# A change to a kernel

A Trainium2 kernel in Tile. Each change is traced through the code before it is run; then its result is given, and at the end why.

## The inputs

From the reference program:

~~~python
kernel_name = 'mk_flamingo_gated_d2_seqx_r8_79eb75'
~~~

The reference program's inputs, by name, type and shape:

~~~text
x: float32 [16, 128, 256]
ctx_2048: float32 [16, 128, 256]
g_xattn: float32 [2]
g_ffn: float32 [2]
L0_xattn_ssm_kernel: float32 [16, 256]
L0_xattn_D: float32 [16]
L0_ffn_w12: float32 [8, 256, 256]
L0_ffn_w3: float32 [8, 256, 128]
L0_ffn_router_w: float32 [8, 256]
L0_ffn_expert_bias: float32 [8]
L0_ffn_sw1: float32 [1024, 256]
L0_ffn_sw2: float32 [1024, 256]
L0_ffn_sw3: float32 [256, 1024]
L1_ffn_Wr: float32 [32, 256]
L1_ffn_br: float32 [32]
L1_ffn_W1: float32 [32, 128, 256]
L1_ffn_W2: float32 [32, 256, 128]
L1_ffn_Ws1: float32 [256, 256]
L1_ffn_Ws2: float32 [256, 256]
~~~

## The kernel

This version passes the check below. Parts that the changes do not touch are left out, as marked.

~~~python
from contextlib import ExitStack
import numpy as np
import concourse.bass as bass
import concourse.tile as tile
from concourse import mybir
from concourse._compat import with_exitstack
from concourse.masks import make_causal_mask, make_identity
F32 = mybir.dt.float32
I32 = mybir.dt.int32
BF16 = mybir.dt.bfloat16
U32 = mybir.dt.uint32
AF = mybir.ActivationFunctionType
ALU = mybir.AluOpType
AX = mybir.AxisListType
P = 128
B = 16
D = 256
KC = D // P
EPS = 1e-5
BIG = 3.0e38
CHUNKS = [(0, 4), (4, 8), (8, 12), (12, 14), (14, 16)]
CH = 4
TOK = CH * P
SSM_H, SSM_I = 16, 8
HALF = B // 2
WARM = 22
E0, SH0, TOPK0 = 8, 8, 2
PARTS0 = [(0, 8), (8, 16)]
NT0 = 8 * TOPK0 + E0 - 1
W0_ROW = 3 * D
E1, SH1, TOPK1, G1 = 32, 2, 6, 8
W0_END = 3 * 4096
NT1 = B * TOPK1 + E1 - 1
ROW = D + 2 * TOPK1
GROUPS = [(0, 4), (4, 8), (8, 12), (12, 14), (14, 15), (15, 16)]
GRP = 6
SURE = 114
FEW = 3
W1_ROW = KC * P + D
W1_END = E1 * W1_ROW
NH, HD = 16, 16
@with_exitstack
def flamingo(ctx: ExitStack, tc: tile.TileContext, a: dict, out: bass.AP):
    nc = tc.nc
    V, S, G, T = nc.vector, nc.scalar, nc.gpsimd, nc.tensor
    base = ctx.enter_context(tc.tile_pool(name="base", bufs=1))
    wpool = ctx.enter_context(tc.tile_pool(name="weights", bufs=1))
    small = ctx.enter_context(tc.tile_pool(name="small", bufs=2))
    dram = ctx.enter_context(tc.tile_pool(name="dram", bufs=1, space=bass.MemoryType.DRAM))
    banks = []
    def bank(tag, name, bufs):
        return banks[-1].tile([P, 512], F32, tag=tag, name=name, bufs=bufs)
    x_all = base.tile([P, B, D], F32, tag="x", name="x")
    xs = [x_all[:, b, :] for b in range(B)]
    def row(name, n):
        t = base.tile([P, n], F32, tag=name, name=name)
        nc.sync.dma_start(out=t, in_=bass.AP(tensor=a[name].tensor, offset=0, ap=[[0, P], [1, n]]))
        return t
    ws = base.tile([P, SH1, W1_ROW], F32, tag="ws", name="ws")
    taps_s = ws[:SSM_H, 0, : P + D]
    d_col = ws[:SSM_H, 0, P + D : P + D + 1]
    nc.scalar.dma_start(out=taps_s, in_=a["ssm_rev"])
    nc.scalar.dma_start(out=d_col, in_=bass.AP(tensor=a["L0_xattn_D"].tensor, offset=0, ap=[[1, SSM_H], [1, 1]]))
    ident = base.tile([P, P], F32, tag="ident", name="ident")
    make_identity(nc, ident)
    causal = base.tile([P, P], F32, tag="causal", name="causal")
    make_causal_mask(nc, causal, mask_val=BIG)
    causal_b = base.tile([P, P], BF16, tag="causal_b", name="causal_b")
    V.tensor_copy(causal_b, causal)
    ident_b = base.tile([P, P], BF16, tag="ident_b", name="ident_b")
    V.tensor_copy(ident_b, ident)
    io_i = base.tile([P, E1], I32, tag="io_i", name="io_i")
    G.iota(io_i, pattern=[[1, E1]], base=0, channel_multiplier=0)
    io_f = base.tile([P, E1], F32, tag="io_f", name="io_f")
    V.tensor_copy(io_f, io_i)
    before_me = base.tile([P, P], BF16, tag="before_me", name="before_me")
# ... lines 77 to 80 left out
    ones_b = base.tile([P, P], BF16, tag="ones_b", name="ones_b")
    V.memset(ones_b, 1.0)
    cum = [base.tile([P, E1], BF16, tag="cum0", name="cum_start")]
    V.memset(cum[0], 0.0)
    pi = base.tile([P, 1], I32, tag="pi", name="pi")
    G.iota(pi, pattern=[[0, 1]], base=0, channel_multiplier=1)
    pf = base.tile([P, 1], F32, tag="pf", name="pf")
    V.tensor_copy(pf, pi)
    V.tensor_scalar_mul(pf, pf, float(P))
    aside_i = base.tile([P, NT1], I32, tag="aside_i", name="aside_i")
    G.iota(aside_i, pattern=[[P, NT1]], base=0, channel_multiplier=1)
    aside = base.tile([P, NT1], F32, tag="aside", name="aside")
    V.tensor_copy(aside, aside_i)
    places_i = base.tile([P, B, TOPK1], I32, tag="places_i", name="places_i")
    G.iota(places_i, pattern=[[P * TOPK1, B], [1, TOPK1]], base=NT1 * P, channel_multiplier=TOPK1)
    places = base.tile([P, B, TOPK1], F32, tag="places", name="places")
    V.tensor_copy(places, places_i)
    gates = base.tile([P, B, TOPK1], F32, tag="gates", name="gates")
    gates0 = base.tile([P, B, TOPK0], F32, tag="gates0", name="gates0")
    places0 = base.tile([P, B, TOPK0], U32, tag="places0", name="places0")
    zeros_b = base.tile([P, P], BF16, tag="zeros_b", name="zeros_b")
    V.memset(zeros_b, 0.0)
    zrow = base.tile([P, E1], F32, tag="zrow", name="zrow")
    V.memset(zrow, 0.0)
    sent = dram.tile([NT1 * P, ROW], F32, tag="sent", name="sent")
    sent0 = [dram.tile([NT0 * P, D], F32, tag=f"sent0_{i}", name=f"sent0_{i}") for i in range(2)]
    parts0 = [dram.tile([NT0 * P, D], F32, tag=f"parts0_{i}", name=f"parts0_{i}") for i in range(2)]
    parts = dram.tile([(NT1 + B * TOPK1) * P, D], F32, tag="parts", name="parts")
    keys = [base.tile([P, KC, 2, P], F32, tag=f"keys{i}", name=f"keys{i}") for i in range(3)]
    for k in keys:
        G.memset(k, 0.0)
    zero = keys[2].rearrange("p c m t -> p (c m t)")[:, :ROW]
    vals = [base.tile([P, NH, 32], F32, tag=f"vals{i}", name=f"vals{i}") for i in range(2)]
    for v in vals:
# ... lines 115 to 117 left out
    for name, n in [("full", E1), ("shift", E1), ("used", 1)]:
        state[name] = base.tile([P, n], F32, tag=f"{name}0", name=f"{name}_start")
        V.memset(state[name], 0.0)
    owners = base.tile([P, len(GROUPS)], F32, tag="owners", name="owners")
    def follow(ins, other, reason):
        tc.add_manual_dep(
            ins.ins,
            other.ins.name,
            mybir.DependencyInfo(mybir.DependencyClass.Sync, mybir.DependencyReason.DATA),
            reason=reason,
        )
    def queue(ins, other):
        tc.add_manual_dep(
            ins.ins,
            other.ins.name,
            mybir.DependencyInfo(mybir.DependencyClass.NoSync, mybir.DependencyReason.SCHED_ONLY),
            reason="the order on an engine",
        )
    def stats(tiles, label, keep=False, behind=None):
        n = len(tiles)
        def new(pool, name, shape):
            if keep:
                return base.tile(shape, F32, tag=f"{name}_{label}", name=f"{name}_{label}")
            return small.tile(shape, F32, tag=name, name=f"{name}_{label}", bufs=3)
        st = small.tile([P, n, 6], F32, tag="st", name=f"st_{label}", bufs=3)
        mv = new(small, "mv", [P, n, 2])
        rs = new(small, "rs", [P, n])
        for i, b in enumerate(tiles):
            ins = V.bn_stats(out=st[:, i, :], in_=xs[b])
            if behind is not None:
# ... lines 148 to 153 left out
    def down_from_end(t):
        return t.rearrange("p (c t) -> p c t", c=KC)[:, :, ::-1]
    def turned(pool, tiles, mv, rs, dst, label, keep=None, scale=1.0, reverse=False):
        n = len(tiles)
        for i in range(0, n, 2):
            tp = bank("tr", f"tp_{label}_{i}", 2)
            m = min(2, n - i)
            for k in range(m):
                if keep is None:
                    xn = pool.tile([P, D], F32, tag="xn", name=f"xn_{label}_{i + k}", bufs=3)
                else:
                    xn = keep(i + k)
                src, to = xs[tiles[i + k]], xn
                if reverse:
                    src, to = down_from_end(src), xn.rearrange("p (c t) -> p c t", c=KC)
# ... lines 169 to 174 left out
    def columns(xT, n):
        return lambda j: xT[:, :, 2 * j * P : min(2 * j + 2, n) * P].rearrange("p c (k t) -> p k c t", t=P)
    with (
        tc.tile_pool(name="conv", bufs=2) as cv,
        tc.tile_pool(name="conv_psum", bufs=2, space=bass.MemoryType.PSUM) as cv_psum,
    ):
        banks.append(cv_psum)
        cT = [cv.tile([P, KC, HALF, P], F32, tag=f"cT{i}", name=f"cT{i}", bufs=1) for i in range(2)]
        V.tensor_tensor(taps_s[:, D - 1 : D], taps_s[:, D - 1 : D], d_col, ALU.add)
        taps = dram.tile([SSM_H, P + D], F32, tag="taps", name="taps")
        nc.scalar.dma_start(out=taps, in_=taps_s)
        toe = [cv.tile([P, 4, D], F32, tag=f"toe{i}", name=f"toe{i}", bufs=1) for i in range(SSM_H // 4)]
        warm = cv_psum.tile([P, KC * TOK], F32, tag="y", name="warm", bufs=3)
        for _ in range(WARM):
            T.matmul(
                warm[:, :TOK].rearrange("p (h t) -> p h t", t=P),
                lhsT=zeros_b,
                rhs=zeros_b.unsqueeze(1).to_broadcast([P, 4, P]),
                start=True,
                stop=True,
            )
        def load_half(i):
            loads = []
            for b in range(i * HALF, (i + 1) * HALF, HALF // 2):
                some = slice(b, b + HALF // 2)
                src = a["x"][some].rearrange("b p d -> p b d")
                loads.append(nc.sync.dma_start(out=x_all[:, some, :], in_=src))
            src = a["ctxT"][:, :, i * HALF : (i + 1) * HALF, :].rearrange("c p b t -> p c (b t)")
            loads.append(nc.sync.dma_start(out=cT[i].rearrange("p c b t -> p c (b t)"), in_=src))
            return loads
        load_half(0)
        toe_loads = []
        for i in range(SSM_H // 4):
            at = taps[4 * i, :]
            ins = nc.sync.dma_start(
                out=toe[i], in_=bass.AP(tensor=at.tensor, offset=at.offset, ap=[[1, P], [P + D, 4], [1, D]])
            )
            toe_loads.append(ins)
        for load in load_half(1):
            follow(load, toe_loads[0], "the first taps are needed first")
        tg_x, tg_f = row("g_xattn", 2), row("g_ffn", 2)
        bias0 = row("L0_ffn_expert_bias", E0)
        br1 = row("L1_ffn_br", E1)
        rw0 = base.tile([P, KC, E0], F32, tag="rw0", name="rw0")
        nc.sync.dma_start(out=rw0, in_=a["rw0"])
        rw1 = base.tile([P, KC, E1], F32, tag="rw1", name="rw1")
        nc.sync.dma_start(out=rw1, in_=a["rw1"])
        wts = wpool.tile([P, W1_END], F32, tag="w", name="wts")
        by_expert = wts.rearrange("p (e n) -> p e n", n=W1_ROW)
        wB = wts[:, : KC * 2 * SH0 * P].rearrange("p (c k n) -> p c k n", c=KC, k=2)
        nc.sync.dma_start(out=wB[:, :, 0], in_=a["sw1"])
        nc.sync.dma_start(out=wB[:, :, 1], in_=a["sw2"])
        at = KC * 2 * SH0 * P
        wC = wts[:, at : at + SH0 * D].rearrange("p (b n) -> p b n", n=D)
        nc.sync.dma_start(out=wC, in_=a["sw3"])
        A0 = at + SH0 * D
        wA = wts[:, A0:W0_END].rearrange("p (e n) -> p e n", n=W0_ROW)
        for kc in range(KC):
            nc.sync.dma_start(out=wA[:, :, kc * D : (kc + 1) * D], in_=a["w12"][:, kc])
        nc.sync.dma_start(out=wA[:, :, KC * D :], in_=a["w3"])
        for i in range(2):
            nc.sync.dma_start(
                out=sent0[i].rearrange("(p n) d -> p n d", n=NT0),
                in_=zero[:, :D].unsqueeze(1).to_broadcast([P, NT0, D]),
            )
        for kc in range(KC):
            nc.sync.dma_start(out=ws[:, :, kc * P : (kc + 1) * P], in_=a["Ws1"][:, kc])
        nc.sync.dma_start(out=ws[:, :, KC * P :], in_=a["Ws2"])
        nc.sync.dma_start(
            out=sent.rearrange("(p n) d -> p n d", n=NT1), in_=zero.unsqueeze(1).to_broadcast([P, NT1, ROW])
        )
        def load_w1(e0, e1):
            for kc in range(KC):
                nc.sync.dma_start(out=by_expert[:, e0:e1, kc * P : (kc + 1) * P], in_=a["W1"][:, kc, e0:e1, :])
            nc.sync.dma_start(out=by_expert[:, e0:e1, KC * P :], in_=a["W2"][:, e0:e1, :])
        load_w1(W0_END // W1_ROW, E1)
        def prepare(i, behind=None):
            qT = cv.tile([P, KC, HALF, P], F32, tag="qT", name=f"qT{i}")
            tiles = list(range(i * HALF, (i + 1) * HALF))
            turned(
                cv,
                tiles,
                *stats(tiles, f"conv{i}", behind=behind),
                lambda j: qT[:, :, 2 * j : 2 * j + 2, :].rearrange("p c k t -> p k c t"),
                f"conv{i}",
                reverse=True,
            )
            return qT
        def convolve(i, qT, between):
            n = KC * HALF
            full = [P, n, SSM_I, SSM_I]
            q, c = (t.rearrange("p k b t -> p (k b) t") for t in (qT, cT[i]))
            for h in range(SSM_H):
                if h in between:
                    between[h](last)
                hs = slice(h * SSM_I, (h + 1) * SSM_I)
                kv = cv.tile([P, n, SSM_I, SSM_I], F32, tag="kv", name=f"kv{i}_{h}", bufs=2)
                G.tensor_tensor(
                    kv, c[:, :, hs].unsqueeze(3).to_broadcast(full), c[:, :, hs].unsqueeze(2).to_broadcast(full), ALU.mult
                )
                t = toe[h // 4][:, h % 4]
                y = cv_psum.tile([P, KC * TOK], F32, tag="y", name=f"y{i}_{h}", bufs=3)
                for lb in range(KC):
                    for kc in range(lb + 1):
# ... lines 279 to 286 left out
                pr = cv.tile(full, F32, tag="pr", name=f"pr{i}_{h}", bufs=2)
                last = V.tensor_tensor(
                    pr,
                    y.rearrange("p (b i j) -> p b j i", b=n, i=SSM_I),
                    q[:, :, hs].unsqueeze(2).to_broadcast(full),
                    ALU.mult,
                )
# ... lines 294 to 301 left out
        def meanwhile(last):
            S.activation(tg_x, tg_x, AF.Tanh)
            S.activation(tg_f, tg_f, AF.Tanh)
            V.tensor_scalar_mul(tg_h, tg_f[:, 0:1], 0.5)
            qTs.append(prepare(1, last))
        tg_h = base.tile([P, 1], F32, tag="tg_h", name="tg_h")
# ... lines 308 to 310 left out
    banks.append(ctx.enter_context(tc.tile_pool(name="psum", bufs=2, space=bass.MemoryType.PSUM)))
    work = ctx.enter_context(tc.tile_pool(name="work", bufs=2))
    BIGS = 4
    def chunk_T(c, label, scale=1.0, norm=None):
        xT = work.tile([P, KC, TOK], F32, tag="xT", name=f"xT_{label}{c}", bufs=4)
        tiles = list(range(*CHUNKS[c]))
        mv, rs = norm or stats(tiles, f"{label}{c}")
        turned(work, tiles, mv, rs, columns(xT, len(tiles)), f"{label}{c}", scale=scale)
        return xT
    def router(xT, n, rw, ne, label):
        lg = bank("tr", f"lg_{label}", 2)
        for t in range(n):
            for kc in range(KC):
                T.matmul(
                    lg[:, t * ne : (t + 1) * ne],
                    lhsT=xT[:, kc, t * P : (t + 1) * P],
                    rhs=rw[:, kc, :],
                    start=(kc == 0),
                    stop=(kc == KC - 1),
                )
        return lg[:, : n * ne].rearrange("p (t e) -> p t e", t=n)
    def top_mask(score, nt, n, k, label, full=False):
        m8 = small.tile([P, nt, 8], F32, tag="m8", name=f"m8_{label}")
        i8 = small.tile([P, nt, 8], U32, tag="i8", name=f"i8_{label}")
# ... lines 335 to 337 left out
        f8 = small.tile([P, nt, 8], F32, tag="f8", name=f"f8_{label}")
        V.tensor_copy(f8, i8)
        eq = small.tile([P, nt, k, n], F32, tag=f"eq{n}_{k}", name=f"eq_{label}", bufs=1)
        mask = small.tile([P, nt, n], F32, tag=f"mask{n}", name=f"mask_{label}")
        V.tensor_tensor(
            eq,
            io_f[:, :n].unsqueeze(1).unsqueeze(1).to_broadcast([P, nt, k, n]),
            f8[:, :, :k].unsqueeze(3).to_broadcast([P, nt, k, n]),
            ALU.is_equal,
        )
# ... lines 348 to 350 left out
    def paced(ins):
        if pace:
            follow(ins, pace[-1], "rows leave in step with the layer beside them")
    def silu_gate(a_ps, b_ps, out, n, label):
        s = work.tile([P, TOK], F32, tag="act", name=f"silu_{label}", bufs=4)[:, :n]
        S.activation(s, a_ps, AF.Tanh, scale=0.5)
        V.scalar_tensor_tensor(s, s, 1.0, a_ps, ALU.add, ALU.mult)
        pace.append(V.tensor_tensor(out, s, b_ps, ALU.mult))
    def sigmoid(lg, add, shape, label):
        s = small.tile(shape, F32, tag=f"s{shape[2]}", name=f"s_{label}")
        if add is not None:
            V.tensor_tensor(s, lg, add, ALU.add)
            lg = s
        S.activation(s, lg, AF.Exp, scale=-1.0)
        V.tensor_scalar_add(s, s, 1.0)
        V.reciprocal(s, s)
        return s
    def choose0(xT, c, masks, eqs):
        b0, b1 = CHUNKS[c]
        n = b1 - b0
        shape = [P, n, E0]
        s = sigmoid(router(xT, n, rw0, E0, f"r0_{c}"), None, shape, f"r0_{c}")
        sel = small.tile(shape, F32, tag="sel0", name=f"sel0_{c}")
        V.tensor_tensor(sel, s, bias0.unsqueeze(1).to_broadcast(shape), ALU.add)
        _, _, eq, mask = top_mask(sel, n, E0, TOPK0, f"e0_{c}", full=True)
        at = slice(b0 % HALF, b0 % HALF + n)
        V.tensor_copy(masks[:, at, :], mask)
        V.tensor_copy(eqs[:, at], eq)
        V.tensor_tensor(eq, eq, s.unsqueeze(2).to_broadcast([P, n, TOPK0, E0]), ALU.mult)
        w = small.tile([P, n, TOPK0], F32, tag="w0", name=f"w_r0_{c}")
        V.tensor_reduce(w, eq, AX.X, ALU.add)
        den = small.tile([P, n], F32, tag="den", name=f"den_r0_{c}", bufs=3)
        V.tensor_reduce(den, w, AX.X, ALU.add)
        V.tensor_scalar_add(den, den, 1e-9)
        V.reciprocal(den, den)
        V.tensor_scalar(den, den, tg_h, None, ALU.mult)
        V.tensor_tensor(gates0[:, b0:b1, :], w, den.unsqueeze(2).to_broadcast([P, n, TOPK0]), ALU.mult)
    def place0(i, masks, eqs):
        shape = [P, HALF, E0]
        cum0 = small.tile([P, HALF + 1, E0], BF16, tag="cum0", name=f"cum0_{i}", bufs=1)
        V.memset(cum0[:, 0, :], 0.0)
        for t in range(HALF):
            V.tensor_tensor(cum0[:, t + 1, :], cum0[:, t, :], masks[:, t, :], ALU.add)
        ps = bank("tr", f"pos0_{i}", 2)
        n = HALF * E0
        T.matmul(ps[:, :n], lhsT=before_me, rhs=masks.rearrange("p t e -> p (t e)"), start=True, stop=False)
        T.matmul(
            ps[:, :n], lhsT=ones_b, rhs=cum0[:, :HALF, :].rearrange("p t e -> p (t e)"), start=False, stop=True
        )
        T.matmul(ps[:, n : n + E0], lhsT=ones_b, rhs=cum0[:, HALF, :], start=True, stop=True)
        up_i = small.tile([P, E0], I32, tag="up_i0", name=f"up_i0_{i}", bufs=1)
        V.tensor_scalar_add(up_i, ps[:, n : n + E0], float(P - 1))
        V.tensor_single_scalar(up_i, up_i, -P, op=ALU.bitwise_and)
        full = small.tile([P, E0], F32, tag="full0_", name=f"full0_{i}", bufs=1)
        V.tensor_copy(full, up_i)
        end = small.tile([P, E0], F32, tag="end0", name=f"end0_{i}", bufs=1)
        V.tensor_tensor_scan(end, full, zrow[:, :E0], 0.0, ALU.add, ALU.add)
        over = small.tile([P, E0], F32, tag="over0", name=f"over0_{i}", bufs=1)
        V.tensor_scalar(over, end, pf, None, ALU.is_le)
        own = small.tile([P, 1], F32, tag="own0", name=f"own0_{i}", bufs=1)
        V.tensor_reduce(own, over, AX.X, ALU.add)
        V.tensor_single_scalar(own, own, float(E0 - 1), op=ALU.min)
        V.tensor_tensor(full, end, full, ALU.subtract)
        slot = small.tile(shape, F32, tag="slot0", name=f"slot0_{i}", bufs=1)
        V.tensor_tensor(
            slot, ps[:, :n].rearrange("p (t e) -> p t e", t=HALF), full.unsqueeze(1).to_broadcast(shape), ALU.add
        )
        V.tensor_tensor(eqs, eqs, slot.unsqueeze(2).to_broadcast([P, HALF, TOPK0, E0]), ALU.mult)
        dst = small.tile([P, HALF, TOPK0], F32, tag="dst0", name=f"dst0_{i}", bufs=1)
        V.tensor_reduce(dst, eqs, AX.X, ALU.add)
        b0, b1 = PARTS0[i]
        V.tensor_copy(places0[:, b0:b1, :], dst)
        ps = bank("tr", f"table0_{i}", 2)
        T.matmul(ps[:, :P], lhsT=own.to_broadcast([P, P]), rhs=ident, start=True, stop=True)
        table = base.tile([P, NT0], I32, tag=f"table0_{i}", name=f"table0_{i}")
        V.tensor_scalar(table, ps[:, :NT0], float(W0_ROW), float(A0), ALU.mult, ALU.add)
        return table
    def choose1(xT, g):
        b0, b1 = GROUPS[g]
        n = b1 - b0
        shape = [P, n, E1]
        lg = router(xT, n, rw1, E1, f"r1_{g}")
        s = sigmoid(lg, br1.unsqueeze(1).to_broadcast(shape), shape, f"r1_{g}")
        v = s.rearrange("p t (g q) -> p (t g) q", q=4)
        hi = small.tile([P, n * G1, 2], F32, tag="hi", name=f"hi_{g}")
        lo = small.tile([P, n * G1, 2], F32, tag="lo", name=f"lo_{g}")
        V.tensor_tensor(hi, v[:, :, 0:2], v[:, :, 2:4], ALU.max)
        V.tensor_tensor(lo, v[:, :, 0:2], v[:, :, 2:4], ALU.min)
        m1 = small.tile([P, n * G1], F32, tag="m1", name=f"m1_{g}")
        m2 = small.tile([P, n * G1], F32, tag="m2", name=f"m2_{g}")
        m3 = small.tile([P, n * G1], F32, tag="m3", name=f"m3_{g}")
        V.tensor_tensor(m1, hi[:, :, 0], hi[:, :, 1], ALU.max)
        V.tensor_tensor(m2, hi[:, :, 0], hi[:, :, 1], ALU.min)
        V.tensor_tensor(m3, lo[:, :, 0], lo[:, :, 1], ALU.max)
        V.tensor_tensor(m2, m2, m3, ALU.max)
        gw = small.tile([P, n, G1], F32, tag="gw", name=f"gw_{g}")
        V.tensor_tensor(gw.rearrange("p t g -> p (t g)"), m1, m2, ALU.add)
        gmask = top_mask(gw, n, G1, 4, f"g1_{g}")
        ms = small.tile(shape, F32, tag="ms", name=f"ms_{g}")
        V.tensor_tensor(
            ms.rearrange("p t (g q) -> p (t g) q", q=4),
            v,
            gmask.rearrange("p t g -> p (t g)").unsqueeze(2).to_broadcast([P, n * G1, 4]),
            ALU.mult,
        )
        m8, f8, eq, mask = top_mask(ms, n, E1, TOPK1, f"e1_{g}", full=True)
        den = small.tile([P, n], F32, tag="den", name=f"den_r1_{g}", bufs=3)
        V.tensor_reduce(den, m8[:, :, :TOPK1], AX.X, ALU.add)
        V.tensor_scalar_add(den, den, 1e-20)
        V.reciprocal(den, den)
        V.tensor_scalar(den, den, 2.5, tg_f[:, 1:2], ALU.mult, ALU.mult)
        V.tensor_tensor(
            gates[:, b0:b1, :], m8[:, :, :TOPK1], den.unsqueeze(2).to_broadcast([P, n, TOPK1]), ALU.mult
        )
        return f8, eq, mask
    def place1(g, f8, eq, mask):
# ... lines 467 to 469 left out
        mb = small.tile(shape, BF16, tag="mb", name=f"mb_{g}", bufs=2)
        V.tensor_copy(mb, mask)
        ps = bank("tr", f"pos_{g}", 2)
        for t in range(n):
            nxt = base.tile([P, E1], BF16, tag=f"cum{(b0 + t + 1) % 8}", name=f"cum{b0 + t + 1}")
# ... lines 475 to 480 left out
        def new(name, n=E1):
            return base.tile([P, n], F32, tag=f"{name}{(g + 1) % 3}", name=f"{name}_{g}")
        up_i = small.tile([P, E1], I32, tag="up_i", name=f"up_i_{g}")
# ... lines 484 to 487 left out
        more = small.tile([P, E1], F32, tag="more", name=f"more_{g}")
        V.tensor_tensor(more, full, state["full"], ALU.subtract)
        end = small.tile([P, E1], F32, tag="end", name=f"end_{g}")
        V.tensor_tensor_scan(end, more, zrow, 0.0, ALU.add, ALU.add)
        V.tensor_scalar(end, end, state["used"], None, ALU.add)
        used = new("used", 1)
        V.tensor_copy(used, end[:, E1 - 1 : E1])
        over = small.tile([P, E1], F32, tag="over", name=f"over_{g}")
        V.tensor_scalar(over, end, pf, None, ALU.is_le)
        V.tensor_reduce(owners[:, g : g + 1], over, AX.X, ALU.add)
        jump = small.tile([P, E1], F32, tag="jump", name=f"jump_{g}")
        V.tensor_tensor(jump, end, full, ALU.subtract)
        diff = small.tile([P, E1], F32, tag="diff", name=f"diff_{g}")
        V.tensor_tensor(diff, jump, state["shift"], ALU.subtract)
        slot = small.tile(shape, F32, tag="slot", name=f"slot_{g}", bufs=2)
        rank = ps[:, : n * E1].rearrange("p (t e) -> p t e", t=n)
        V.tensor_tensor(slot, rank, state["full"].unsqueeze(1).to_broadcast(shape), ALU.is_lt)
        V.tensor_tensor(slot, slot, diff.unsqueeze(1).to_broadcast(shape), ALU.mult)
        V.tensor_tensor(slot, rank, slot, ALU.subtract)
        V.tensor_tensor(slot, slot, jump.unsqueeze(1).to_broadcast(shape), ALU.add)
        shift = new("shift")
        V.scalar_tensor_tensor(shift, more, 0.0, diff, ALU.is_gt, ALU.mult)
        V.tensor_tensor(shift, shift, state["shift"], ALU.add)
        state.update(full=full, used=used, shift=shift)
        V.tensor_tensor(eq, eq, slot.unsqueeze(2).to_broadcast([P, n, TOPK1, E1]), ALU.mult)
        dst_f = small.tile([P, n, TOPK1], F32, tag="dst_f", name=f"dstf_{g}", bufs=2)
        V.tensor_reduce(dst_f, eq, AX.X, ALU.add)
        dst = small.tile([P, n, TOPK1], U32, tag="dst", name=f"dst_{g}", bufs=2)
        V.tensor_copy(dst, dst_f)
        return f8, dst
    def up(w, xT, n, name):
        ps = bank("mm", name, 2)[:, :n]
        for kc in range(KC):
            T.matmul(ps, lhsT=w(kc), rhs=xT[:, kc, :n], start=(kc == 0), stop=(kc == KC - 1))
        return ps
    def down(hids, ws, gate, tiles, label):
        o = bank("so", f"o_{label}", 2)
        for k, (t, _) in enumerate(tiles):
            for j, (h, w) in enumerate(zip(hids, ws)):
                T.matmul(
# ... lines 528 to 532 left out
                )
        for k, (t, b) in enumerate(tiles):
            V.scalar_tensor_tensor(xs[b], o[:, k * D : (k + 1) * D], gate(t), xs[b], ALU.mult, ALU.add)
    def pairs(b0, b1):
        return [[(b - b0, b) for b in range(i, min(i + 2, b1))] for i in range(b0, b1, 2)]
    def shared0(c, norm):
        b0, b1 = CHUNKS[c]
        n = (b1 - b0) * P
        tiles = pairs(b0, b1)
        got, hs = {}, [None] * SH0
        def turn():
            got["xT"] = chunk_T(c, "s0", norm=norm)
        def hidden(j):
            cols = slice(j * P, (j + 1) * P)
            p1 = up(lambda kc: wB[:, kc, 0, cols], got["xT"], n, f"pg_{c}_{j}")
            p2 = up(lambda kc: wB[:, kc, 1, cols], got["xT"], n, f"pu_{c}_{j}")
            hs[j] = work.tile([P, TOK], F32, tag="h", name=f"hs{c}_{j}", bufs=3)[:, :n]
            silu_gate(p1, p2, hs[j], n, f"{c}_{j}")
        def back(j):
            if j == 0:
                got["o"] = [bank("so", f"os{c}_{i}", 2) for i in range(len(tiles))]
                for o in got["o"]:
                    T.matmul(
                        o.rearrange("p (h t) -> p h t", t=P),
                        lhsT=zeros_b,
                        rhs=ident_b.unsqueeze(1).to_broadcast([P, 4, P]),
                        start=True,
                        stop=False,
                    )
            for o, ts in zip(got["o"], tiles):
                for k, (t, _) in enumerate(ts):
                    T.matmul(
                        o[:, k * D : (k + 1) * D],
                        lhsT=hs[j][:, t * P : (t + 1) * P],
                        rhs=wC[:, j, :],
                        start=False,
                        stop=(j == SH0 - 1 and k == len(ts) - 1),
                    )
        def add():
            for o, ts in zip(got["o"], tiles):
                for k, (_, b) in enumerate(ts):
                    V.scalar_tensor_tensor(xs[b], o[:, k * D : (k + 1) * D], tg_h, xs[b], ALU.mult, ALU.add)
        def step(j):
            if j < SH0:
                hidden(j)
            if j > 0:
                back(j - 1)
        return [turn] + [lambda j=j: step(j) for j in range(SH0 + 1)] + [add]
    def after(ins, others, reason):
        for other in others:
            follow(ins, other, reason)
    norms0 = {}
    def sends0(i):
        b0, b1 = PARTS0[i]
        chunks = [c for c in range(len(CHUNKS)) if b0 <= CHUNKS[c][0] < b1]
        got = {}
        scatters = []
        def norm(c):
            n = CHUNKS[c][1] - CHUNKS[c][0]
            tiles = list(range(*CHUNKS[c]))
            rows = [work.tile([P, ROW], F32, tag="row", name=f"row0_{b}", bufs=8) for b in tiles]
            got.setdefault("rows", []).extend(rows)
            got["xT"] = xT = work.tile([P, KC, TOK], F32, tag="xT", name=f"xT_f0{c}", bufs=4)
            norms0[c] = stats(tiles, f"f0{c}", keep=True)
            turned(work, tiles, *norms0[c], columns(xT, n), f"f0{c}", keep=lambda k: rows[k][:, :D])
        def choose(c):
            if c == chunks[0]:
                got["masks"] = small.tile([P, HALF, E0], BF16, tag="masks0", name=f"masks0_{i}", bufs=1)
                got["eqs"] = small.tile([P, HALF, TOPK0, E0], F32, tag="eqs0", name=f"eqs0_{i}", bufs=1)
            choose0(got["xT"], c, got["masks"], got["eqs"])
        def place():
            got["table"] = place0(i, got["masks"], got["eqs"])
        def send(t):
            for k in range(TOPK0):
                ins = G.indirect_dma_start(
                    out=sent0[i][:, :],
                    out_offset=bass.IndirectOffsetOnAxis(ap=places0[:, b0 + t, k : k + 1], axis=0),
                    in_=got["rows"][t][:, :D],
                    in_offset=None,
                )
                for other in scatters:
                    tc.declare_no_dep(ins.ins, other.ins, reason="no two of the rows sent share a place")
                scatters.append(ins)
                if k == 0:
                    paced(ins)
        steps = []
        for c in chunks:
            steps += [lambda c=c: norm(c), lambda c=c: choose(c)]
        return steps + [place] + [lambda t=t: send(t) for t in range(b1 - b0)], got, scatters
    def tiles0(i, got, scatters, tag="so"):
        group = {}
        def load(t):
            n = min(2, NT0 - t)
            offsets = nc.values_load_multi_w_load_instructions(
                got["table"][0:1, t : t + n],
                engines=[mybir.EngineType.Activation],
                min_val=A0,
                max_val=A0 + (E0 - 1) * W0_ROW,
                skip_runtime_bounds_check_because="the table holds where the weights of experts begin",
            )[1]
            rows = work.tile([P, 2, D], F32, tag="got0", name=f"got0_{i}_{t}", bufs=3)[:, :n]
            ins = nc.sync.dma_start(
                out=rows, in_=sent0[i][t * P : (t + n) * P, :].rearrange("(g p) d -> p g d", p=P)
            )
            after(ins, scatters, "a tile's rows come from any batch")
            group.update(offsets=offsets, rows=rows)
        def two(t):
            load(t)
            m = min(2, NT0 - t)
            tp = bank("tr", f"xt0_{i}_{t}", 2)
            gu = bank("mm", f"gu{i}_{t}", 2)
            eo = bank(tag, f"eo0_{i}_{t}", 2)
            wt = work.tile([P, 2, W0_ROW], F32, tag="big", name=f"wt0_{i}_{t}", bufs=BIGS)
            for u in range(m):
                g = u
                S.copy(wt[:, u], wts[:, bass.ds(group["offsets"][g], W0_ROW)])
                for kc in range(KC):
                    at = u * D + kc * P
                    T.transpose(tp[:, at : at + P], group["rows"][:, g, kc * P : (kc + 1) * P], ident)
            xt = work.tile([P, TOK], F32, tag="act", name=f"xts0_{i}_{t}", bufs=4)
            V.tensor_copy(xt[:, : m * D], tp[:, : m * D])
            for half in range(2):
                for u in range(m):
                    for kc in range(KC):
                        w = kc * D + half * P
                        T.matmul(
                            gu[:, half * D + u * P : half * D + (u + 1) * P],
                            lhsT=wt[:, u, w : w + P],
                            rhs=xt[:, u * D + kc * P : u * D + (kc + 1) * P],
                            start=(kc == 0),
                            stop=(kc == KC - 1),
                        )
            h = work.tile([P, D], F32, tag="av", name=f"h0_{i}_{t}", bufs=2)[:, : m * P]
            silu_gate(gu[:, : m * P], gu[:, D : D + m * P], h, m * P, f"t{i}_{t}")
            for u in range(m):
                T.matmul(
                    eo[:, u * D : (u + 1) * D],
                    lhsT=h[:, u * P : (u + 1) * P],
                    rhs=wt[:, u, KC * D :],
                    start=True,
                    stop=True,
                )
            y = work.tile([P, 2, D], F32, tag="ey", name=f"ey0_{i}_{t}", bufs=3)
            S.copy(y[:, :m, :].rearrange("p i d -> p (i d)"), eo[:, : m * D])
            nc.sync.dma_start(
                out=parts0[i][t * P : (t + m) * P, :].rearrange("(u p) d -> p u d", p=P), in_=y[:, :m, :]
            )
        return [lambda t=t: two(t) for t in range(0, NT0, 2)]
    def combine0(b):
        i = next(i for i in range(2) if b < PARTS0[i][1])
        part = work.tile([P, 2, D], F32, tag="act", name=f"part0_{b}", bufs=4)
        for k in range(TOPK0):
            G.indirect_dma_start(
                out=part[:, k, :],
                out_offset=None,
                in_=parts0[i][:, :],
                in_offset=bass.IndirectOffsetOnAxis(ap=places0[:, b, k : k + 1], axis=0),
            )
        for k in range(TOPK0):
            V.scalar_tensor_tensor(xs[b], part[:, k, :], gates0[:, b, k : k + 1], xs[b], ALU.mult, ALU.add)
    def attend(b, xT, b0):
        kz, v = keys[b % 3], vals[b % 2]
        got = {}
        def load():
            for m in range(2):
                for r in range(4):
                    at = slice(32 * r + HD * m, 32 * r + HD * (m + 1))
                    nc.sync.dma_start(out=kz[at, :, m, :], in_=a["ctxT"][:, at, b, :].rearrange("c p t -> p c t"))
            nc.sync.dma_start(out=v[:, :, :HD], in_=a["ctx"][b].rearrange("t (h d) -> t h d", d=HD))
            got["ex"] = work.tile([P, NH, P], F32, tag="big", name=f"ex{b}", bufs=BIGS)
            got["mn"] = small.tile([P, NH], F32, tag="mx", name=f"mn{b}", bufs=3)
        def scores(half):
            if half == 0:
                load()
            ex, mn = got["ex"], got["mn"]
            cols = slice((b - b0) * P, (b - b0 + 1) * P)
            scs, products = {}, []
            for r in (2 * half, 2 * half + 1):
                scs[r] = bank("sc", f"sc{b}_{r}", 2)
                ins = T.matmul(
                    scs[r].rearrange("p (h t) -> p h t", t=P),
                    lhsT=ident_b,
                    rhs=causal_b.unsqueeze(1).to_broadcast([P, 4, P]),
                    start=True,
                    stop=False,
                )
                products.append(ins)
            with tc.high_priority():
                for kc in range(KC):
                    for r in scs:
# ... lines 723 to 741 left out
        def turn():
            got["pT"] = pT = work.tile([P, NH, P], F32, tag="big", name=f"pT{b}", bufs=BIGS)
            for r in range(4):
                tp = bank("tr", f"pt{b}_{r}", 2)
                for i in range(4):
                    T.transpose(tp[:, i * P : (i + 1) * P], got["ex"][:, 4 * r + i, :], ident)
                dst = pT[:, 4 * r : 4 * r + 4, :].rearrange("p h t -> p (h t)")
                if r == 3:
                    S.copy(dst, tp)
                else:
                    pace.append(V.tensor_copy(dst, tp))
        def values():
# ... lines 754 to 765 left out
            got["oS"] = oS = work.tile([P, NH // 4, P], F32, tag="act", name=f"oS{b}", bufs=4)
            S.copy(oS.rearrange("p j t -> p (j t)"), oT)
        def add():
            o = bank("tr", f"av{b}", 2)
            for j in range(NH // 4):
                T.transpose(o[:, j * P : (j + 1) * P], got["oS"][:, j, :], ident)
            o = o.rearrange("p (h d) -> p h d", d=32)
            rd = small.tile([P, NH], F32, tag="rd", name=f"rd{b}", bufs=3)
            V.reciprocal(rd, o[:, :, HD])
            av = work.tile([P, NH, HD], F32, tag="av", name=f"avs{b}")
            V.scalar_tensor_tensor(
                av, o[:, :, :HD], tg_x[:, 1:2], rd.unsqueeze(2).to_broadcast([P, NH, HD]), ALU.mult, ALU.mult
            )
            pace.append(V.tensor_tensor(xs[b], xs[b], av.rearrange("p h d -> p (h d)"), ALU.add))
        return [lambda: scores(0), lambda: scores(1), turn, values, add]
    def shared1(mv, rs, g):
        b0, b1 = GROUPS[g]
        n = (b1 - b0) * P
        got, hs = {}, []
        def turn():
            got["xT"] = xT = work.tile([P, KC, TOK], F32, tag="xT", name=f"xTs_{g}", bufs=4)
            turned(work, list(range(b0, b1)), mv, rs, columns(xT, b1 - b0), f"s1{g}")
        def hidden(j):
            ps = up(lambda kc: ws[:, j, kc * P : (kc + 1) * P], got["xT"], n, f"p1_{g}_{j}")
            r = work.tile([P, TOK], F32, tag="act", name=f"relu_{g}_{j}", bufs=4)[:, :n]
            S.activation(r, ps, AF.Relu)
            h = work.tile([P, TOK], F32, tag="h", name=f"h1_{g}_{j}", bufs=3)[:, :n]
            S.activation(h, r, AF.Square)
            hs.append(h)
        def back(i, ts):
            down(hs, [ws[:, j, KC * P :] for j in range(SH1)], lambda t: tg_f[:, 1:2], ts, f"sh{g}_{i}")
# ... lines 797 to 802 left out
    def dispatch(g):
        b0, b1 = GROUPS[g]
        n = b1 - b0
        got = {}
        def norm():
            got["rows"] = rows = [
                work.tile([P, ROW], F32, tag="row", name=f"row{b}", bufs=8) for b in range(b0, b1)
            ]
            got["xT"] = xT = work.tile([P, KC, TOK], F32, tag="xT", name=f"xT1_{g}", bufs=4)
            tiles = list(range(b0, b1))
            got["norm"] = stats(tiles, f"f1{g}", keep=True)
            turned(work, tiles, *got["norm"], columns(xT, n), f"f1{g}", keep=lambda k: rows[k][:, :D])
        def choose():
            got["chosen"] = choose1(got["xT"], g)
        def place():
            got["placed"] = place1(g, *got["chosen"])
        def send(t):
            row = got["rows"][t]
            expert, dst = got["placed"]
            V.tensor_scalar_add(row[:, D : D + TOPK1], expert[:, t, :TOPK1], 1.0)
            V.tensor_copy(row[:, D + TOPK1 :], places[:, b0 + t, :])
            for k in range(TOPK1):
                ins = G.indirect_dma_start(
                    out=sent[:, :],
                    out_offset=bass.IndirectOffsetOnAxis(ap=dst[:, t, k : k + 1], axis=0),
                    in_=row,
                    in_offset=None,
                )
                for other in scatters:
                    tc.declare_no_dep(ins.ins, other.ins, reason="no two of the rows sent share a place")
                scatters.append(ins)
                if k == 0:
                    paced(ins)
# ... lines 836 to 842 left out
    def begin(c):
        aT[c] = chunk_T(c, "at", -(HD**-0.5))
    def part(b, i):
        c = next(c for c in range(len(CHUNKS)) if b < CHUNKS[c][1])
        if b not in begun:
            begun[b] = attend(b, aT[c], CHUNKS[c][0])
        begun[b][i]()
# ... lines 850 to 868 left out
    def woven(*lists):
        at = [((i + 0.5) / len(l), k, step) for k, l in enumerate(lists) for i, step in enumerate(l)]
        for _, _, step in sorted(at, key=lambda x: x[:2]):
            step()
    def nothing():
        pass
    def sums0(c):
        return [lambda b=b: combine0(b) for b in range(*CHUNKS[c])]
    def with_sums0(c):
        steps = shared0(c, norms0[c])
        for k, add in enumerate(sums0(c)):
            steps[3 + k] = lambda now=steps[3 + k], add=add: (now(), add())
        return steps + [nothing, lambda: begin(c), nothing]
# ... lines 882 to 885 left out
    woven(shared0(0, norms0[0]), sendA[2:] + [nothing] * 2)
    more = shared0(1, norms0[1])
    woven(tiles0(0, gotA, scatA, "sc"), [nothing] * 3 + sendB + [nothing] * 6, more[:5])
    woven(sums0(0), more[5:8])
    begin(0)
    beside = [
        lambda: more[8:-1] + [lambda: (more[-1](), [step() for step in sums0(1)])] + tiles0(1, gotB, scatB)
        + [lambda: begin(1), nothing],
        lambda: with_sums0(2),
# ... lines 895 to 905 left out
    def at(b, i):
        return lambda: part(b, i)
    def some(n):
        def steps():
            for _ in range(n):
                next(fill)()
        return steps
# ... lines 913 to 921 left out
    own = base.tile([P, 1], F32, tag="own", name="own")
    V.tensor_reduce(own, owners, AX.X, ALU.add)
    own_i = base.tile([P, 1], I32, tag="own_i", name="own_i")
    V.tensor_copy(own_i, own)
    V.tensor_single_scalar(own_i, own_i, E1 - 1, op=ALU.bitwise_and)
    V.tensor_copy(own, own_i)
    ps = bank("tr", "table", 2)
    T.matmul(ps[:, :P], lhsT=own.to_broadcast([P, P]), rhs=ident, start=True, stop=True)
    owner = base.tile([P, P], F32, tag="owner", name="owner")
    V.tensor_scalar_add(owner, ps[:, :P], 1.0)
    table = base.tile([P, P], I32, tag="table", name="table")
    V.tensor_scalar(table, ps[:, :P], float(W1_ROW), None, ALU.mult)
    used_i = base.tile([P, 1], I32, tag="used_i", name="used_i")
    V.tensor_copy(used_i, state["used"])
    results, summed = [], []
    def last_tile(c):
        return GROUPS[c][1] * TOPK1 + E1 - 1
    def group(b):
        return next(c for c, (b0, b1) in enumerate(GROUPS) if b < b1)
    def load_results(part, b, k0, n_tiles):
        at = NT1 * P + b * P * TOPK1
        src = parts[at : at + P * TOPK1, :].rearrange("(p k) d -> p k d", k=TOPK1)
        load = nc.sync.dma_start(out=part, in_=src[:, k0 : k0 + 2])
        for ins in results[n_tiles:]:
            tc.declare_no_dep(load.ins, ins.ins, reason="later tiles have no row of a chunk that is summed")
        after(load, results[:n_tiles], "a chunk's results come from any of the first tiles")
        summed.append(load)
    todo = [(b, k0) for b in range(GROUPS[FEW][0]) for k0 in range(0, TOPK1, 2)]
    fetched = []
    def fetch(t):
        b, k0 = todo.pop(0)
        part = work.tile([P, 2, D], F32, tag="act", name=f"part{b}_{k0}", bufs=4)
        load_results(part, b, k0, min(t - 5, len(results)))
        fetched.append((t, b, k0, part))
    def add_fetched():
        _, b, k0, part = fetched.pop(0)
        for k in range(2):
            V.scalar_tensor_tensor(xs[b], part[:, k, :], gates[:, b, k0 + k : k0 + k + 1], xs[b], ALU.mult, ALU.add)
        if k0 + 2 == TOPK1:
            nc.sync.dma_start(out=out[b], in_=xs[b])
    def sum_last(b):
        part = work.tile([P, TOPK1, D], F32, tag="big", name=f"part{b}", bufs=BIGS)
        for k0 in range(0, TOPK1, 2):
            load_results(part[:, k0 : k0 + 2], b, k0, len(results))
        for k in range(TOPK1):
            S.activation(part[:, k, :], part[:, k, :], AF.Copy, scale=gates[:, b, k : k + 1])
        s = work.tile([P, D], F32, tag="xn", name=f"sum{b}", bufs=3)
        V.tensor_reduce(s, part.rearrange("p k d -> p d k"), AX.X, ALU.add)
        V.tensor_tensor(xs[b], xs[b], s, ALU.add)
        nc.sync.dma_start(out=out[b], in_=xs[b])
    def tiles1(t0, t1):
        for t in range(t0, t1):
            if t % GRP == 0:
                n = min(GRP, NT1 - t)
                offsets = nc.values_load_multi_w_load_instructions(
                    table[0:1, t : t + n],
                    engines=[mybir.EngineType.Activation],
                    min_val=0,
                    max_val=(E1 - 1) * W1_ROW,
                    skip_runtime_bounds_check_because="the table holds numbers of experts times their weights' size",
                )[1]
                rows = work.tile([P, GRP, ROW], F32, tag="big", name=f"got{t}", bufs=BIGS)[:, :n]
                load = nc.sync.dma_start(out=rows, in_=sent[t * P : (t + n) * P, :].rearrange("(g p) d -> p g d", p=P))
                after(load, scatters, "a tile's rows come from any batch")
            if t % 2 == 0:
# ... lines 987 to 991 left out
                wt = work.tile([P, 2, W1_ROW], F32, tag="xT", name=f"wt{t}", bufs=4)
# ... lines 993 to 997 left out
                xt = work.tile([P, 2 * D], F32, tag="h", name=f"xts{t}", bufs=3)
# ... lines 999 to 1009 left out
                r = work.tile([P, ROW], F32, tag="row", name=f"er{t}", bufs=8)[:, : m * P]
                S.activation(r, eh[:, : m * P], AF.Relu)
                h = work.tile([P, D], F32, tag="xn", name=f"ehs{t}", bufs=3)[:, : m * P]
# ... lines 1013 to 1021 left out
                y = work.tile([P, 2, D], F32, tag=("ey", "got0")[t // 6 % 2], name=f"ey{t}", bufs=3)
                S.copy(y[:, :m, :].rearrange("p i d -> p (i d)"), eo[:, : m * D])
            if t % GRP == 0:
                mine = small.tile([P, GRP, TOPK1], F32, tag="mine", name=f"mine{t}", bufs=4)[:, :n]
                ins = V.tensor_tensor(
                    mine,
                    rows[:, :, D : D + TOPK1],
                    owner[:, t : t + n].unsqueeze(2).to_broadcast([P, n, TOPK1]),
                    ALU.is_equal,
                )
                follow(ins, turned_rows, "not needed before")
                V.tensor_tensor(mine, mine, rows[:, :, D + TOPK1 :], ALU.mult)
                to_f = small.tile([P, GRP], F32, tag="to_f", name=f"to_f{t}", bufs=3)[:, :n]
                V.tensor_reduce(to_f, mine, AX.X, ALU.add)
                to = small.tile([P, GRP], U32, tag="to", name=f"to{t}", bufs=8)[:, :n]
# ... lines 1037 to 1043 left out
            for other in results:
                tc.declare_no_dep(ins.ins, other.ins, reason="no two results share a place")
            for load in summed:
                tc.declare_no_dep(ins.ins, load.ins, reason="later tiles have no row of a chunk that is summed")
            results.append(ins)
            while fetched and (fetched[0][0] <= t - 3 or len(fetched) > 2):
# ... lines 1050 to 1054 left out
    while fetched:
        add_fetched()
    used = nc.values_load(
        used_i[0:1, 0:1],
        min_val=0,
        max_val=NT1 * P,
        skip_runtime_bounds_check_because="no more tiles are given out than there are",
    )
    with tc.If(used > SURE * P):
        tiles1(SURE, NT1)
    for b in range(GROUPS[FEW][0], B):
        sum_last(b)
def _rows(w):
    w = np.moveaxis(w, -1, 0)
    return np.moveaxis(w.reshape(KC, P, *w.shape[1:]), 0, 1)
# ... lines 1070 to 1094 left out
def kernel(**inputs):
# ... lines 1096 to 1100 left out
    for name, v in laid.items():
        v = np.ascontiguousarray(v)
        arrays[f"in_{name}"] = v
        args[name] = nc.dram_tensor(f"in_{name}", v.shape, mybir.dt.from_np(v.dtype), kind="ExternalInput").ap()
    out = nc.dram_tensor("out_0", (B, P, D), F32, kind="ExternalOutput").ap()
    with tile.TileContext(nc) as tc:
        flamingo(tc, args, out)
    r = run_bass_kernel_spmd(nc, [arrays], core_ids=[0])
    return r.results[0]["out_0"]
~~~

## The check

Each version is built for the chip and then run in the instruction-level simulator with its race detector on. The run must end, and the outputs must be finite and agree with the reference within bounds. A version can fail by a data race, a semaphore race, a deadlock, NaN or inf, wrong values, a read of memory that it has not written, or a refusal by the build. The simulator fills memory that was never written with NaN and refuses most reads of bytes that still belong to an earlier tile. Tile gives a tile its slot at its first write; tiles of one tag take their slots in the order in which the code first writes them, while other ready work may be reordered; a deadlock over slots is found when the kernel is built.

## Change 1, to the kernel above

~~~diff
--- before.py
+++ after.py
@@ -27,6 +27,7 @@
 E0, SH0, TOPK0 = 8, 8, 2
 PARTS0 = [(0, 8), (8, 16)]
 NT0 = 8 * TOPK0 + E0 - 1
+SURE0 = 16
 W0_ROW = 3 * D
 E1, SH1, TOPK1, G1 = 32, 2, 6, 8
 W0_END = 3 * 4096
@@ -422,9 +423,11 @@
         V.tensor_copy(places0[:, b0:b1, :], dst)
         ps = bank("tr", f"table0_{i}", 2)
         T.matmul(ps[:, :P], lhsT=own.to_broadcast([P, P]), rhs=ident, start=True, stop=True)
+        used = base.tile([P, 1], I32, tag=f"used0_{i}", name=f"used0_{i}")
+        V.tensor_copy(used, end[:, E0 - 1 :])
         table = base.tile([P, NT0], I32, tag=f"table0_{i}", name=f"table0_{i}")
         V.tensor_scalar(table, ps[:, :NT0], float(W0_ROW), float(A0), ALU.mult, ALU.add)
-        return table
+        return table, used
     def choose1(xT, g):
         b0, b1 = GROUPS[g]
         n = b1 - b0
@@ -601,7 +604,7 @@
                 got["eqs"] = small.tile([P, HALF, TOPK0, E0], F32, tag="eqs0", name=f"eqs0_{i}", bufs=1)
             choose0(got["xT"], c, got["masks"], got["eqs"])
         def place():
-            got["table"] = place0(i, got["masks"], got["eqs"])
+            got["table"], got["used"] = place0(i, got["masks"], got["eqs"])
         def send(t):
             for k in range(TOPK0):
                 ins = G.indirect_dma_start(
@@ -677,7 +680,17 @@
             nc.sync.dma_start(
                 out=parts0[i][t * P : (t + m) * P, :].rearrange("(u p) d -> p u d", p=P), in_=y[:, :m, :]
             )
-        return [lambda t=t: two(t) for t in range(0, NT0, 2)]
+        def rest():
+            used = nc.values_load(
+                got["used"][0:1, 0:1],
+                min_val=0,
+                max_val=NT0 * P,
+                skip_runtime_bounds_check_because="no more tiles are given out than there are",
+            )
+            with tc.If(used > SURE0 * P):
+                for t in range(SURE0, NT0, 2):
+                    two(t)
+        return [lambda t=t: two(t) for t in range(0, SURE0, 2)] + [rest]
     def combine0(b):
         i = next(i for i in range(2) if b < PARTS0[i][1])
         part = work.tile([P, 2, D], F32, tag="act", name=f"part0_{b}", bufs=4)
~~~

### Trace

1. The diff, hunk by hunk.
 - Hunk 1 adds the constant `SURE0 = 16`.
 - Hunk 2, in `place0`, adds an I32 tile `used0_{i}` of [P, 1] in `base`, a VectorE copy from `end[:, E0 - 1 :]`, and a second return value.
 - Hunk 3 unpacks it into `got["used"]`.
 - Hunk 4, in `tiles0`, runs `two` for t = 0..14 unconditionally. A new step `rest` loads `used` into registers and runs t = 16, 18, 20, 22 under `tc.If(used > SURE0 * P)`. Inside are tags `got0`, `big`, `act`, `av`, `ey`, PSUM `tr`, `mm` and `sc` or `so`, and DRAM `sent0[i]`, `parts0[i]`. The step list goes from 12 entries to 9.

2. Constant check. `NT0 = 8 * TOPK0 + E0 - 1` = 23. The old list `range(0, 23, 2)` gives 12 steps. The new one gives 0, 2, ..., 14 (8 steps), then `rest` with 16, 18, 20, 22. At t = 22, `m = min(2, NT0 - t)` = 1. All 23 tiles are covered, none twice.

3. Is 16 a safe count? A half holds 8 batches of 128 tokens with two choices each: 2048 rows, or 16 full tiles. Each expert's count is rounded up by `+ (P - 1)` and `bitwise_and -P`, so the scan's last value is at least 2048 and at most 23 * 128 = 2944. With a total of 2048 every place lies in tiles 0..15. With more, the condition `used > 2048` holds and all remaining tiles run. No place in `places0` can point at a skipped tile, so the values follow.

4. Who writes `used`, and is it right? `V.tensor_tensor_scan(end, full, zrow[:, :E0], 0.0, ALU.add, ALU.add)` writes `end` whole before the new copy. Later code only reads `end`. The counts come from `lhsT=ones_b` over all 128 partitions, so every partition holds the same total, and partition 0 is a valid one to load. `end[:, E0 - 1 :]` is [P, 1], matching `used`. An fp32 to int32 copy on VectorE between SBUF tiles is legal, and 2944 is exact in fp32, below the 2^24 that the Trainium skill's VectorE page names as the limit. The bound `max_val=NT0 * P` is 2944.

5. Tags `used0_0` and `used0_1` are distinct, while layer 1's `new("used", 1)` forms `used0`, `used1`, `used2`, and its start tile is `used0`. With the suffix, `used0_0` collides with none. Growth is one word of payload per tile before padding; no space question arises.

6. Is `got["used"]` set when `rest` is traced? For i = 0, `place` is a sendA step and `two(0)` already needs `got["table"]`, written in the same statement. For i = 1 the same holds for sendB. The closure reads the dict when the step runs. Closed by `got["table"], got["used"] = place0(...)`.

7. First `If`, in `woven(tiles0(0, gotA, scatA, "sc"), ..., more[:5])`. `rest` sits at 8.5/9 = 0.944. `more[:5]` ends at 4.5/5 = 0.9. The printed `sends0(1)` has chunks 2, 3, 4: six steps, a place and eight sends. If `sendB` is that list (its assignment is left out), 3 + 15 + 6 = 24 entries have their last real step at 17.5/24 = 0.73. So `rest` comes last.
 Live across it are two `so` banks of chunk 1, `xT`, and `hs3` in tag `h`. The block uses `sc` for `eo`, `av` for `h`, and neither `xT` nor `h` as tags. Do its tags meet a slot freed only after the block? `act` tiles end in `silu_gate` or in the matmuls before it, `big` holds only earlier `wt` tiles, and `tr` and `mm` tiles are short. None is held.

8. The `so` banks are in the middle of an accumulation (`start=False`) while the block's matmuls start groups in other banks. The Trainium skill's PSUM page says `first_mm` clears bits only in the bank it writes, on the quadrants written. Two live tiles are on separate banks, since [P, 512] F32 is 2 KiB. The partial sums stay.

9. Second `If`, in `beside[0]`: `more[8:-1]` (2), one combined step, 9 tile steps, 2 more: 14 entries, `rest` at index 11. How these are woven with attention is left out. If it is against 20 attention steps, 11.5/14 = 0.821 falls between step 15 (0.775) and step 16 (0.825), that is, after one batch's `scores(0)`.
 Then `ex` may hold one of `BIGS = 4` slots until `turn`, after the block. The block needs four `wt` tiles in turn, each freed by its own `eo` matmuls inside the block. Three free slots suffice, and with a `pT` also held two remain; one is enough to advance. An `oS` held in `act` leaves three of four. The shared-expert `so` banks were closed by `more[-1]` before `tiles0(1)`. On the printed lines no cycle appears, though the exact interleaving cannot be checked.

10. Slots reused inside a block: t = 16, 18, 20, 22 needs four `got0` and `ey` tiles from three slots. Each release comes from a reader inside the block: transposes for `got0`, the store for `ey`. The scheduling is of the block as a unit, and the releasing instructions precede the next first write in it.

11. Ordering over the block's edge. `load` inside follows every scatter through `after(ins, scatters, ...)`, and those sends are traced before. `silu_gate` appends block instructions to `pace`, so a later `paced` may make a send outside follow one inside. Could a skipped branch starve that wait? That edge is handed to Tile, which generates all semaphores. `sum_last` has edges of the same direction onto `results` from inside `tc.If(used > SURE * P)`, so the branch form is accepted. No raw wait or increment is written here.

12. Readers of the block's output: `combine0` gathers from `parts0[i][:, :]`, the whole tensor, after `rest` in trace order for both halves (`sums0(0)` after the weave of `tiles0(0, gotA, scatA, "sc")`, `with_sums0(2)` after `beside[0]`). The tracked write-to-read dependency therefore includes the block's stores. If the branch is skipped, the unwritten rows 2048 and up are not indexed, per step 3.

13. Weights: inside the block `S.copy(wt[:, u], wts[:, bass.ds(...)])` reads `wts` with offsets loaded on Activation, the engine that copies. The offset bound is A0 + 7 * W0_ROW, and the clamp `ALU.min` with E0 - 1 keeps unused tiles in range. A later reload of `wts` is ordered by the tracked read.

14. `rest` reads `got["used"]` on the engines through `values_load`; the tile is written only once and in its own slot, so no later write races with those loads. The shorter list shifts positions in `woven` but drops no work. Whether the left-out `fill` counts depend on this list is not shown.

15. Weighing. Coverage, threshold, dtype, lifetime and ordering all hold. The riskiest new access is the `big` and `act` allocation inside the second block beside live attention tiles, closed by `bufs=BIGS` leaving a free slot and by in-block releases. A build-time slot deadlock there is the leading residual risk. The forecast is that the version passes, probably with little time saved since padding makes the condition almost always true.

Verdict before the run: it passes the check (chance of passing: 70 in 100).

### Result

The version deadlocked.

~~~text
DeadlockException: Deadlock detected!
Tile xn_at1_3_2865 (needed by I-2866, InstTensorScalarPtr from kernel.py::170) is waiting for a slot of tag 'xn' of pool 'work' (bufs=3); all of that tag's slots are held by xn_at1_0_2851, xn_at1_1_2855, xn_at1_2_2861.
Tile sc4_2_2974 (needed by I-2975, InstMatmult from kernel.py::725) is waiting for a slot of tag 'sc' of pool 'psum' (bufs=2); all of that tag's slots are held by sc4_0_2910, sc4_1_2912.
Tile wt0_1_16_2689 (needed by I-2678, BassTileConditionalBlock from kernel.py::690) is waiting for a slot of tag 'big' of pool 'work' (bufs=4); only 2 of that tag's slots are held (by ex3_2589, pT2_2646), but this control-flow block can't start until as many are free as its body uses.
If the tiles on a line above must be live at the same time, raise bufs= for their tag or give some of them another tag.
  line 1119, in kernel: with tile.TileContext(nc) as tc:
~~~

## Trying a fix

The conditional block that starts with `wt0_1_16` is the `If` in `rest` for half 1. It waits until as many `big` slots are free as its body uses. Its four passes (16, 18, 20, 22) each take a `wt`, so four of `BIGS` = 4 are likely asked for, while `ex3` and `pT2` hold two. Their readers, `turn` of batch 3 and `values` of batch 2, likely stand behind the block, as do the readers that would free the `xn` and `sc` tiles. Step 9 counted one free slot as enough, which suits loose instructions but not a block. The returned list with `[rest]`, used in `beside[0]`, sets this off. The block can go to a place without attention tiles: after the weave of `tiles0(0, gotA, scatA, "sc")` and before `begin(0)`. There chunk 1 holds both `so` banks, so its `eo` needs `sc`, as in half 0.

~~~diff
--- before.py
+++ after.py
@@ -900,8 +900,9 @@
     more = shared0(1, norms0[1])
     woven(tiles0(0, gotA, scatA, "sc"), [nothing] * 3 + sendB + [nothing] * 6, more[:5])
+    tiles0(1, gotB, scatB, "sc")[-1]()
     woven(sums0(0), more[5:8])
     begin(0)
     beside = [
-        lambda: more[8:-1] + [lambda: (more[-1](), [step() for step in sums0(1)])] + tiles0(1, gotB, scatB)
+        lambda: more[8:-1] + [lambda: (more[-1](), [step() for step in sums0(1)])] + tiles0(1, gotB, scatB)[:-1] + [nothing]
         + [lambda: begin(1), nothing],
         lambda: with_sums0(2),
~~~

At the new place no `ex` or `pT` exists, so `big` can empty, and the tags match those of the half 0 block traced just before it. The table, the count and all sends of half 1 are traced by then, and its tiles 16 to 22 depend on none of tiles 0 to 15. `nothing` keeps the list at 14 entries. Risks left are a paced send that meets the earlier block, and a race or register limit which the deadlock hid; these weigh less. Chance of passing: 80 in 100.

The patched version passed the check.

The run confirms that the `If` of half 1 is built and passes before `begin(0)`; it was not run on a chip. The patch cures the fault for the check and keeps both conditionals, but gives up the overlap of those tiles with attention. "starts with `wt0_1_16`" is false: `two` calls `load` first, which writes `got0`. That all sends of half 1 are traced by then rests on the left-out assignment of `sendB`.

## Why change 1 failed

The rule that decides the case comes from the message: a control-flow block starts only when as many slots of a tag are free as its body uses. The message prints no number for the body, but it shows that two free slots of `big` were too few. Taken in turn, the body's four `wt` tiles could do with one slot, so releases inside the body do not lower the count to that. That the readers of `ex3` and `pT2` stand behind the block is inferred, since the lines that weave attention with `beside[0]` are left out. Before the change each `wt` of half 1 took one slot at a time with no conditional around it, so it could wait for one attention tile and go on.

On a chip. The build stops while the instructions are being ordered, so no program exists and nothing reaches a chip.

The trace in hindsight. Step 9 went wrong: "Three free slots suffice, and with a `pT` also held two remain; one is enough to advance." It reached the right tag, place and count of free slots, then assumed that the block may start with one slot and recycle it inside. Step 10 holds for what happens inside the block: "Each release comes from a reader inside the block". It leaves out entry. It even says that the block is scheduled as a unit, without drawing the consequence for entry.

Step 9 also pictured one `ex`, with a `pT` only possibly held; both were. Its line that an `oS` held in `act` "leaves three of four" counts rightly but gives no safety, by the same rule: each call of `two` writes two `act` tiles, eight in the body, so all four slots must be free at entry, though the message names only `big`. Step 15's claim of `bufs=BIGS` "leaving a free slot" falls with it, though that step named a slot deadlock there as the leading residual risk.

Step 7 weighs the first block by the tiles held across it, and its conclusion stands: the patched version leaves that block where it was and passes. The second block passes beside it with the same tags, `sc` for `eo` included.

To carry over. When straight-line tile work moves under a `tc.If`, count, for each tag whose tiles in the body are all first written there, how many tiles the whole body writes, up to `bufs`, and check that so many slots are free at entry, beside every tile of that tag whose readers come after the block. Releases inside the body do not lower that count.
